# A change to a kernel

A Trainium2 kernel in Tile. Each change is traced through the code before it is run; then its result is given, and at the end why.

## The reference

~~~python
import numpy as np
import jax
import jax.numpy as jnp
def _softmax(x, axis=-1):
    return jax.nn.softmax(x, axis=axis)
def _gelu(x):
    return jax.nn.gelu(x, approximate=True)
def _silu(x):
    return jax.nn.silu(x)
def _sigmoid(x):
    return jax.nn.sigmoid(x)
def _layernorm(x, axis=-1, eps=1e-05):
    m = jnp.mean(x, axis=axis, keepdims=True)
    v = jnp.var(x, axis=axis, keepdims=True)
    return (x - m) / jnp.sqrt(v + eps)
def _scatter_add(tgt, idx, src, axis=0):
    return tgt.at[idx].add(src)
def _segment_sum(src, seg, n):
    return jax.ops.segment_sum(src, seg, n)
kernel_name = 'mk_prb_d1_jaxref_r8_6bbae1'
def setup_inputs(seed: int=0):
    np.random.seed(seed)
    _w = jnp.asarray
    def _L0_attn_setup():
        import jax, jax.numpy as jnp
        import numpy as np
        B, S, E = (4, 128, 128)
        H = 16
        D = E // H
        key = jax.random.key(seed)
        kx, kq, kk, kv, ko = jax.random.split(key, 5)
        scale = 1.0 / np.sqrt(2.0 * E)
        return {'x': jax.random.normal(kx, (B, S, E), dtype=jnp.float32), 'Wq': jax.random.normal(kq, (E, E), dtype=jnp.float32) * scale, 'Wk': jax.random.normal(kk, (E, E), dtype=jnp.float32) * scale, 'Wv': jax.random.normal(kv, (E, E), dtype=jnp.float32) * scale, 'Wo': jax.random.normal(ko, (E, E), dtype=jnp.float32) * scale}
    _L0_attn_in = _L0_attn_setup()
    def _L0_ffn_setup():
        import jax, jax.numpy as jnp
        import numpy as np
        S, B, H = (256, 1, 128)
        N_HEADS = 16
        HEAD_DIM = H // N_HEADS
        E, K, F = (8, 2, 256)
        EPS = 1e-05
        def layernorm(x, w, b):
            mu = jnp.mean(x, axis=-1, keepdims=True)
            var = jnp.mean(jnp.square(x - mu), axis=-1, keepdims=True)
            return (x - mu) * jax.lax.rsqrt(var + EPS) * w + b
        key = jax.random.key(seed)
        ks = jax.random.split(key, 8)
        std = 0.02
        return {'x': jax.random.normal(ks[0], (S, B, H), dtype=jnp.float32), 'ln1_w': jnp.ones((H,), jnp.float32), 'ln1_b': jnp.zeros((H,), jnp.float32), 'in_proj_w': jax.random.normal(ks[1], (3 * H, H), jnp.float32) * std, 'in_proj_b': jnp.zeros((3 * H,), jnp.float32), 'out_proj_w': jax.random.normal(ks[2], (H, H), jnp.float32) * std, 'out_proj_b': jnp.zeros((H,), jnp.float32), 'ln2_w': jnp.ones((H,), jnp.float32), 'ln2_b': jnp.zeros((H,), jnp.float32), 'router_w': jax.random.normal(ks[3], (E, H), jnp.float32) * std, 'w1': jax.random.normal(ks[4], (E, H, F), jnp.float32) * std, 'w2': jax.random.normal(ks[5], (E, F, H), jnp.float32) * std}
    _L0_ffn_in = _L0_ffn_setup()
    _d = {'L0_attn_x': _L0_attn_in['x'], 'L0_attn_Wq': _L0_attn_in['Wq'], 'L0_attn_Wk': _L0_attn_in['Wk'], 'L0_attn_Wv': _L0_attn_in['Wv'], 'L0_attn_Wo': _L0_attn_in['Wo'], 'L0_ffn_ln1_w': _L0_ffn_in['ln1_w'], 'L0_ffn_ln1_b': _L0_ffn_in['ln1_b'], 'L0_ffn_in_proj_w': _L0_ffn_in['in_proj_w'], 'L0_ffn_in_proj_b': _L0_ffn_in['in_proj_b'], 'L0_ffn_out_proj_w': _L0_ffn_in['out_proj_w'], 'L0_ffn_out_proj_b': _L0_ffn_in['out_proj_b'], 'L0_ffn_ln2_w': _L0_ffn_in['ln2_w'], 'L0_ffn_ln2_b': _L0_ffn_in['ln2_b'], 'L0_ffn_router_w': _L0_ffn_in['router_w'], 'L0_ffn_w1': _L0_ffn_in['w1'], 'L0_ffn_w2': _L0_ffn_in['w2']}
    _x0 = _d['L0_attn_x']
    _d['L0_attn_x'] = jax.random.normal(jax.random.fold_in(jax.random.key(seed), 1), (32, 256, 128), dtype=_x0.dtype)
    del _x0
    return _d
def reference(L0_attn_x, L0_attn_Wq, L0_attn_Wk, L0_attn_Wv, L0_attn_Wo, L0_ffn_ln1_w, L0_ffn_ln1_b, L0_ffn_in_proj_w, L0_ffn_in_proj_b, L0_ffn_out_proj_w, L0_ffn_out_proj_b, L0_ffn_ln2_w, L0_ffn_ln2_b, L0_ffn_router_w, L0_ffn_w1, L0_ffn_w2):
    def _L0_attn_ref(x, Wq, Wk, Wv, Wo):
        import jax, jax.numpy as jnp
        import numpy as np
        B, S, E = (4, 128, 128)
        H = 16
        D = E // H
        b, s, e = x.shape
        def split_heads(t):
            return t.reshape(b, s, H, D).transpose(0, 2, 1, 3)
        q = split_heads(x @ Wq)
        k = split_heads(x @ Wk)
        v = split_heads(x @ Wv)
        qc = q - q.mean(axis=-1, keepdims=True)
        kc = k - k.mean(axis=-1, keepdims=True)
        cov = jnp.einsum('bhsd,bhtd->bhst', qc, kc) / D
        q_var = jnp.var(q, axis=-1, ddof=1)
        k_var = jnp.var(k, axis=-1, ddof=1)
        var_comp = q_var[..., :, None] * k_var[..., None, :] / D
        scores = cov + var_comp
        attn = jax.nn.softmax(scores, axis=-1)
        out = jnp.einsum('bhst,bhtd->bhsd', attn, v)
        out = out.transpose(0, 2, 1, 3).reshape(b, s, e)
        return out @ Wo
    def _L0_ffn_ref(x, ln1_w, ln1_b, in_proj_w, in_proj_b, out_proj_w, out_proj_b, ln2_w, ln2_b, router_w, w1, w2):
        import jax, jax.numpy as jnp
        import numpy as np
        S, B, H = (256, 1, 128)
        N_HEADS = 16
        HEAD_DIM = H // N_HEADS
        E, K, F = (8, 2, 256)
        EPS = 1e-05
        def layernorm(x, w, b):
            mu = jnp.mean(x, axis=-1, keepdims=True)
            var = jnp.mean(jnp.square(x - mu), axis=-1, keepdims=True)
            return (x - mu) * jax.lax.rsqrt(var + EPS) * w + b
        s, b, h = x.shape
        hn = layernorm(x, ln1_w, ln1_b)
        qkv = hn @ in_proj_w.T + in_proj_b
        q, k, v = jnp.split(qkv, 3, axis=-1)
        q = q.reshape(s, b, N_HEADS, HEAD_DIM)
        k = k.reshape(s, b, N_HEADS, HEAD_DIM)
        v = v.reshape(s, b, N_HEADS, HEAD_DIM)
        scores = jnp.einsum('sbnd,tbnd->bnst', q, k) / np.sqrt(HEAD_DIM)
        causal = jnp.tril(jnp.ones((s, s), bool))
        scores = jnp.where(causal[None, None], scores, -jnp.inf)
        probs = jax.nn.softmax(scores, axis=-1)
        attn = jnp.einsum('bnst,tbnd->sbnd', probs, v).reshape(s, b, h)
        attn = attn @ out_proj_w.T + out_proj_b
        x1 = x + attn
        hn2 = layernorm(x1, ln2_w, ln2_b).reshape(s * b, h)
        logits = hn2 @ router_w.T
        rp = jax.nn.softmax(logits, axis=-1)
        topw, topi = jax.lax.top_k(rp, K)
        gates = jnp.sum(jax.nn.one_hot(topi, E, dtype=hn2.dtype) * topw[..., None], axis=1)
        hmid = jax.nn.gelu(jnp.einsum('th,ehf->tef', hn2, w1), approximate=False)
        y = jnp.einsum('tef,efh->th', hmid * gates[:, :, None], w2)
        return x1 + y.reshape(s, b, h)
    x = L0_attn_x
    xn = _layernorm(x, axis=-1)
    x = x + _L0_attn_ref(xn, L0_attn_Wq, L0_attn_Wk, L0_attn_Wv, L0_attn_Wo) + _L0_ffn_ref(xn, L0_ffn_ln1_w, L0_ffn_ln1_b, L0_ffn_in_proj_w, L0_ffn_in_proj_b, L0_ffn_out_proj_w, L0_ffn_out_proj_b, L0_ffn_ln2_w, L0_ffn_ln2_b, L0_ffn_router_w, L0_ffn_w1, L0_ffn_w2)
    return x
_drawn_inputs = setup_inputs
def setup_inputs(seed=0):
    import zlib
    import numpy as np
    out = dict(_drawn_inputs(seed))
    spreads = {'L0_ffn_ln1_w': (1.0, 0.6),
     'L0_ffn_ln1_b': (0.0, 0.8),
     'L0_ffn_in_proj_b': (0.0, 0.643),
     'L0_ffn_out_proj_b': (0.0, 0.1),
     'L0_ffn_ln2_w': (1.0, 0.6),
     'L0_ffn_ln2_b': (0.0, 0.8)}
    factors = {'L0_attn_Wq': 8.0,
     'L0_attn_Wk': 8.0,
     'L0_attn_Wv': 3.477,
     'L0_attn_Wo': 3.471,
     'L0_ffn_in_proj_w': 5.426,
     'L0_ffn_out_proj_w': 3.585,
     'L0_ffn_router_w': 8.0,
     'L0_ffn_w1': 8.0,
     'L0_ffn_w2': 8.0}
    for name, (base, spread) in spreads.items():
        noise = np.random.default_rng([zlib.crc32(name.encode()), seed]).standard_normal(out[name].shape)
        drawn = base * np.exp(spread * noise) if base else spread * noise
        out[name] = jnp.asarray(drawn.astype(out[name].dtype))
    for name, factor in factors.items():
        out[name] = (out[name] * factor).astype(out[name].dtype)
    return out
~~~

## The kernel

This version passes the check below. Parts that the changes do not touch are left out, as marked.

~~~python
import math
from contextlib import ExitStack
import numpy as np
import concourse.bass as bass
import concourse.tile as tile
from concourse import mybir
# ... lines 7 to 12 stand in the diff
AX = mybir.AxisListType
PSUM = bass.MemoryType.PSUM
P = 128
NB = 32
SEQ = 256
NH, HD = 16, 8
NE, FF = 8, 256
NCHUNK = 16
NTILE = 64
BLK = 256
NBLK = 2 * NTILE * P // BLK + NE - 1
ROW = P + 1
EPS = 1e-5
NEG = -1.0e30
C_ID = 0
C_PAD = C_ID + P
C_VAR = C_PAD + 2 * P
# ... lines 30 to 37 stand in the diff
C_BLK = C_ONES + P
C_BEFORE = C_BLK + NBLK
C_ALL = C_BEFORE + NE * NE
def constants():
    c = np.zeros((P, C_ALL), np.float32)
    c[:, C_ID:C_ID + P] = np.eye(P)
    for n in range(NH):
        g, m = n // 2 % 2, n // 4 * 2 + n % 2
        for d in range(HD):
            c[8 * n:8 * n + 8, C_PAD + g * P + 16 * m + d] -= 1.0 / HD
            c[8 * n + d, C_PAD + g * P + 16 * m + d] += 1.0
    for m in range(8):
        c[16 * m:16 * m + 8, C_VAR + 16 * m + 8] = 1.0 / (HD - 1)
        c[16 * m + 9, C_ONE9] = 1.0
# ... lines 52 to 58 stand in the diff
    c[:, C_ONES:C_ONES + P] = 1.0
    c[:, C_BLK:C_BLK + NBLK] = BLK * np.arange(NBLK)
    e = np.arange(NE)
    c[:, C_BEFORE:C_BEFORE + NE * NE] = (e[None, :] < e[:, None]).reshape(1, -1)
    return c
@with_exitstack
def block_kernel(
    ctx: ExitStack,
    tc: tile.TileContext,
    x: bass.AP,
    Wq: bass.AP,
    Wk: bass.AP,
    Wv: bass.AP,
    Wo: bass.AP,
# ... lines 73 to 81 left out
    w1: bass.AP,
    w2: bass.AP,
    consts: bass.AP,
    out: bass.AP,
):
    nc = tc.nc
    ctx.enter_context(nc.allow_non_contiguous_dma(reason="vectors over partitions"))
    xv = x.rearrange("s (i c k) e -> i c s k e", c=4, k=4)
    cp = ctx.enter_context(tc.tile_pool(name="cp", bufs=1))
    cst = cp.tile([P, C_ALL], F32, name="cst")
    nc.sync.dma_start(cst, consts)
    ident = cst[:, C_ID:C_ID + P]
    cpad = cst[:, C_PAD:C_PAD + 2 * P]
# ... lines 95 to 102 stand in the diff
    lg = cp.tile([P, NTILE, NE], F32, name="lg")
    dp = ctx.enter_context(tc.tile_pool(name="dp", bufs=1, space=bass.MemoryType.DRAM))
    resd = dp.tile([NB, SEQ, P], F32, name="resd")
    xsd = dp.tile([NBLK * BLK, ROW], F32, name="xsd")
    ysd = dp.tile([NBLK * BLK, P], F32, name="ysd")
    posd = dp.tile([NB, SEQ, 2], I32, name="posd")
    xsd_views = dram_disjoint_views(xsd, 2 * NTILE)
    rv = resd.rearrange("s (i c k) e -> i c s k e", c=4, k=4)
    vec = cp.tile([P, 7], F32, name="vec")
    for n, v in enumerate((ln1_w, ln1_b, ln2_w, ln2_b)):
        nc.gpsimd.dma_start(vec[:, n:n + 1], v.rearrange("(p o) -> p o", o=1))
    nc.gpsimd.dma_start(vec[:, 4:7], in_proj_b.rearrange("(t p) -> p t", p=P))
    l1w, l1b, l2w, l2b = (vec[:, n:n + 1] for n in range(4))
# ... lines 116 to 121 stand in the diff
    nc.vector.tensor_scalar(one9s, half, one9, None, ALU.mult)
    mhalf = cp.tile([P, 4, 1], F32, name="mhalf")
    nc.vector.memset(mhalf, -0.5)
    wv = cp.tile([P, P], F32, name="wv")
    wo = cp.tile([P, P], F32, name="wo")
    inT = cp.tile([P, 3, P], F32, name="inT")
# ... lines 128 to 133 stand in the diff
        opw = ld.tile([P, P], F32, name="opw")
        nc.scalar.dma_start(opw, out_proj_w)
        rw = ld.tile([NE, P], F32, name="rw")
        nc.scalar.dma_start(rw, router_w)
        qkw = ld.tile([P, 2, P], F32, name="qkw")
        nc.scalar.dma_start(qkw[:, 0, :], Wq)
        nc.scalar.dma_start(qkw[:, 1, :], Wk)
        nc.scalar.dma_start(wv, Wv)
        nc.scalar.dma_start(wo, Wo)
        pt = pld.tile([P, 4, P], F32, tag="pt", name="pt0")
# ... lines 144 to 151 stand in the diff
        nc.tensor.transpose(pt[:, 2, 0:NE], rw, ident[0:NE, 0:NE])
        qkT = ld.tile([P, 2, P], F32, name="qkT")
        nc.vector.tensor_copy(qkT, pt[:, 0:2, :])
        nc.vector.tensor_copy(rT, pt[:, 2, 0:NE])
        for n in range(2):
# ... lines 157 to 320 stand in the diff
    ) as b2, tc.tile_pool(name="c2", bufs=2) as c2, tc.tile_pool(
        name="psc", bufs=3, space=PSUM
    ) as psc, tc.tile_pool(name="pav", bufs=1, space=PSUM) as pav, tc.tile_pool(
        name="pb", bufs=1, space=PSUM
    ) as pb:
        NV = 3
        vaugs = []
        for n in range(NV):
            va = b1.tile([P, 2, NH, 32], F32, tag=f"va{n}", name=f"va{n}")
            nc.gpsimd.memset(va, 0.0)
            for h in range(2):
                nc.gpsimd.memset(
                    va.rearrange("p i (m h) d -> p (i m) h d", h=2)[:, :, h, 16 + h:17 + h], 1.0
                )
            vaugs.append(va)
        mts = []
        for n in range(2):
            mt = b1.tile([P, 2, P], F32, tag=f"mt{n}", name=f"mt{n}")
            nc.gpsimd.memset(mt, 0.0)
            mts.append(mt)
        NU = 2 * NB
        xs, ot, qas, kas, pps, sqs, exs, pos, oas, res = {}, {}, {}, {}, {}, {}, {}, {}, {}, {}
        def gather(s):
            xs[s] = b2.tile([P, SEQ], F32, tag="xs", name=f"xs{s}", bufs=3)
            nc.gpsimd.tensor_copy(xs[s].rearrange("p (i c k) -> p i c k", c=4, k=4), xs_all[:, :, :, :, s])
            res[s] = b2.tile([P, 2, P], F32, tag="res", name=f"res{s}", bufs=NB // 2 + 4)
            nc.sync.dma_start(res[s], resd[s].rearrange("(i t) e -> t i e", t=P))
        def values(s):
            pv = pb.tile([P, 2, P], F32, tag="pb", name=f"bv{s}")
            for ti in range(2):
                nc.tensor.matmul(pv[:, ti, :], xs[s][:, ti * P:(ti + 1) * P], wv, start=True, stop=True)
            vo = vaugs[s % NV].rearrange("p i (m h) d -> p (i m) h d", h=2)
            pi = pv.rearrange("p i (m h d) -> p (i m) h d", h=2, d=HD)
            for h in range(2):
                nc.scalar.copy(vo[:, :, h, 8 * h:8 * h + 8], pi[:, :, h])
        def project(u):
            s, g = divmod(u, 2)
            pps[u] = pp = pb.tile([P, 2, SEQ], F32, tag="pb", name=f"pp{u}")
# ... lines 359 to 362 left out
        def variances(u):
            pp = pps[u]
            nc.tensor.matmul(pp, cvar, sqs.pop(u), start=False, stop=True, skip_group_check=True)
            qas[u] = qa = b2.tile([P, SEQ], F32, tag="qa", name=f"qa{u}", bufs=4)
            nc.scalar.copy(qa, pp[:, 0, :])
        def keys(u):
            pp = pps.pop(u)[:, 1, :]
            kas[u] = ka = b2.tile([P, 2, SEQ], F32, tag="ka", name=f"ka{u}", bufs=4)
            nc.vector.tensor_scalar(ka[:, 0, :], pp, one9, half[:, 0:1], ALU.add, ALU.mult)
            nc.scalar.activation(ka[:, 1, :], pp, AF.Identity, bias=one9s[:, 1:2], scale=half[:, 1:2])
        def scores(t):
            sm, sT = [], []
            for x in range(2):
                if 0 <= t + LEAD + x < 8 * NU:
                    y = t + LEAD + x
                    sm.append((y, psc.tile([P, 2, SEQ], F32, tag="sm", name=f"sm{y}")))
                if 0 <= t + x < 8 * NU:
                    y = t + x
                    sT.append((y, psc.tile([P, 2, SEQ], F32, tag="sT", name=f"sT{y}")))
            for i in range(2):
                for y, sc in sm:
                    u, h, r = y // 8, y // 4 % 2, 32 * (y % 4)
                    nc.tensor.matmul(
                        sc[:, i, :], qas[u][r:r + 32, i * P:(i + 1) * P], kas[u][r:r + 32, h, :],
                        start=True, stop=True,
                    )
                for y, sc in sT:
                    u, h, r = y // 8, y // 4 % 2, 32 * (y % 4)
                    nc.tensor.matmul(
                        sc[:, i, :], kas[u][r:r + 32, h, i * P:(i + 1) * P], qas[u][r:r + 32, :],
                        start=True, stop=True,
                    )
            for y, sc in sm:
                o = 32 * (y % 4) + 16 * (y // 4 % 2) + 9
                nc.vector.tensor_reduce(mts[y // 8 % 2][:, :, o:o + 1], sc, AX.X, ALU.max, negate=True)
            for y, sc in sT:
                exs[y] = b2.tile([P, 2, SEQ], F32, tag="ex", name=f"ex{y}", bufs=10)
                nc.scalar.activation(exs[y], sc, AF.Exp, scale=1.0 / HD)
        def lessen(u):
            pm_ = pb.tile([P, 2, P], F32, tag="pb", name=f"pm{u}")
            for si in range(2):
                nc.tensor.transpose(pm_[:, si, :], mts[u % 2][:, si, :], ident)
            nc.vector.tensor_tensor(qas[u], qas[u], pm_.rearrange("p i s -> p (i s)"), ALU.add)
        def weigh(u, h):
            s, g = divmod(u, 2)
            if h == 0:
                pos[u] = pav.tile([P, SEQ], F32, tag="pav", name=f"pav{u}")
            for ti in range(2):
                for j in range(4):
                    nc.tensor.matmul(
                        pos[u][32 * j:32 * j + 32, :],
                        vaugs[s % NV][:, ti, 4 * j + 2 * g + h, :],
                        exs[8 * u + 4 * h + j][:, ti, :],
                        start=(h == 0 and ti == 0),
                        stop=(h == 1 and ti == 1),
                    )
            if h == 1:
                oas[u] = b2.tile([P, SEQ], F32, tag="oa", name=f"oa{u}")
                nc.scalar.copy(oas[u], pos.pop(u))
        def divide(u):
            s, g = divmod(u, 2)
            pt = pav.tile([P, 2, P], F32, tag="pav", name=f"pt{u}")
            oa = oas.pop(u)
            for si in range(2):
                nc.tensor.transpose(pt[:, si, :], oa[:, si * P:(si + 1) * P], ident)
            ptv = pt.rearrange("p i (j r) -> p (i j) r", r=32)
            den = b2.tile([P, 8, 2], F32, tag="den", name=f"den{u}")
            nc.vector.reciprocal(den, ptv[:, :, 16:18])
            if g == 0:
                ot[s] = b2.tile([P, 2, P], F32, tag="ot", name=f"ot{s}")
            nc.vector.tensor_tensor(
                ot[s].rearrange("p i (j g h d) -> p (i j) g h d", g=2, h=2, d=HD)[:, :, g],
                ptv[:, :, 0:16].rearrange("p a (h d) -> p a h d", d=HD),
                den.unsqueeze(3).to_broadcast([P, 8, 2, HD]),
                ALU.mult,
            )
        def turn(s):
            pt = pb.tile([P, 2, P], F32, tag="pb", name=f"po{s}")
            o = ot.pop(s)
            for si in range(2):
                nc.tensor.transpose(pt[:, si, :], o[:, si, :], ident)
            oT = b2.tile([P, SEQ], F32, tag="oT", name=f"boT{s}")
            nc.vector.tensor_copy(oT, pt.rearrange("p i s -> p (i s)"))
            return oT
        def close(s, oT):
            py = pb.tile([P, 2, P], F32, tag="pb", name=f"py{s}")
            for i in range(2):
                nc.tensor.matmul(py[:, i, :], oT[:, i * P:(i + 1) * P], wo, start=True, stop=True)
            nc.vector.tensor_tensor(res[s], res[s], py, ALU.add)
# ... lines 452 to 456 left out
        io = iota.unsqueeze(1).to_broadcast(all8)
        def over8(ap):
            return ap.to_broadcast(all8)
        def first_max(src, m, oh):
            t = gt["t"]
            yield nc.vector.tensor_reduce(m, src, AX.X, ALU.max)
            yield nc.vector.tensor_tensor(t, src, over8(m), ALU.is_equal)
            yield nc.vector.tensor_tensor(t, t, io, ALU.mult)
            yield nc.vector.tensor_reduce(gt["m"], t, AX.X, ALU.min)
            yield nc.vector.tensor_tensor(oh, io, over8(gt["m"]), ALU.is_equal)
        def route():
# ... lines 468 to 471 left out
            yield nc.vector.tensor_reduce(m, lg, AX.X, ALU.max)
            yield nc.vector.tensor_tensor(lg, lg, over8(m), ALU.subtract)
            yield nc.scalar.activation(lg, lg, AF.Exp)
            yield nc.vector.tensor_reduce(m, lg, AX.X, ALU.add)
            yield nc.vector.reciprocal(m, m)
            yield nc.vector.tensor_tensor(lg, lg, over8(m), ALU.mult)
            yield from first_max(lg, g1, oh1)
            yield nc.vector.scalar_tensor_tensor(lg, oh1, -2.0, lg, ALU.mult, ALU.add)
            yield from first_max(lg, g2, oh2)
            a, b = r_tile("cnt0", NTILE, NE), r_tile("cnt1", NTILE, NE)
            yield nc.vector.tensor_tensor(a, oh1, oh2, ALU.add)
            d = 1
            while d < NTILE:
                yield nc.vector.tensor_tensor(b[:, d:], a[:, d:], a[:, 0:NTILE - d], ALU.add)
# ... lines 486 to 489 left out
            nc.tensor.matmul(pc[:, 0, :], cst[:, C_TRI:C_TRI + P], a[:, NTILE - 1, :], start=True, stop=True)
            nc.tensor.matmul(pc[:, 1, :], cst[:, C_ONES:C_ONES + P], a[:, NTILE - 1, :], start=True, stop=True)
            n8 = r_tile("n8", 2, NE)
            yield nc.vector.tensor_copy(n8, pc)
            cmp1 = r_tile("cmp1", NE, NBLK)
            blks = cst[:, C_BLK:C_BLK + NBLK]
            yield nc.vector.tensor_tensor(
                cmp1,
                n8[:, 1, :].unsqueeze(2).to_broadcast([P, NE, NBLK]),
                blks.unsqueeze(1).to_broadcast([P, NE, NBLK]),
# ... lines 500 to 502 left out
            yield nc.vector.tensor_reduce(nb, cmp1, AX.X, ALU.add)
            yield nc.vector.tensor_scalar(nb, nb, float(BLK), None, ALU.mult)
            cmp2 = r_tile("cmp2", NE, NE)
            before = cst[:, C_BEFORE:C_BEFORE + NE * NE].rearrange("p (a b) -> p a b", b=NE)
            yield nc.vector.tensor_tensor(
                cmp2, before, nb.rearrange("p e o -> p o e").to_broadcast([P, NE, NE]), ALU.mult
            )
            base = r_tile("base", NE, 1)
            yield nc.vector.tensor_reduce(base, cmp2, AX.X, ALU.add)
            yield nc.vector.tensor_tensor(nb, base, nb, ALU.add)
            yield nc.vector.tensor_tensor(
                cmp1.rearrange("p e n -> p (e n)").rearrange("p (n e) -> p n e", e=NE),
                blks.unsqueeze(2).to_broadcast([P, NBLK, NE]),
                nb.rearrange("p e o -> p o e").to_broadcast([P, NBLK, NE]),
                ALU.is_ge,
            )
            eb = r_tile("eb", NBLK, 1)
            yield nc.vector.tensor_reduce(
                eb, cmp1.rearrange("p e n -> p (e n)").rearrange("p (n e) -> p n e", e=NE), AX.X, ALU.add
            )
            ebi = r_tile("ebi", NBLK, 1, dt=I32)
            yield nc.vector.tensor_scalar(ebi, eb, float(NE - 1), None, ALU.min)
            yield nc.vector.tensor_tensor(
                n8[:, 0, :], n8[:, 0, :], base.rearrange("p e o -> p (e o)"), ALU.add
            )
            yield nc.vector.tensor_scalar(n8[:, 0, :], n8[:, 0, :], -1.0, None, ALU.add)
            yield nc.vector.tensor_tensor(a, a, n8[:, 0:1, :].to_broadcast(all8), ALU.add)
            posi = r_tile("posi", NTILE, 2, dt=I32)
            for n, oh in enumerate((oh1, oh2)):
                yield nc.vector.tensor_tensor(oh, oh, a, ALU.mult)
                yield nc.vector.tensor_reduce(m, oh, AX.X, ALU.add)
# ... lines 534 to 544 left out
            for n in range(2):
                yield nc.gpsimd.tensor_copy(zx[:, :, P:ROW], gt[f"g{n + 1}"])
                for k in range(NTILE):
                    yield nc.gpsimd.indirect_dma_start(
                        xsd_views[n * NTILE + k],
                        bass.IndirectOffsetOnAxis(ap=posi[:, k, n:n + 1], axis=0),
                        zx[:, k, :],
                        None,
                    )
        xb, wb, hb, yb = {}, {}, {}, {}
        def fetch(n):
            xb[n] = c2.tile([P, 2, ROW], F32, tag="xb", name=f"xb{n}", bufs=5)
            nc.sync.dma_start(xb[n], xsd[n * BLK:(n + 1) * BLK].rearrange("(p j) w -> p j w", j=2))
            e = nc.sync.value_load(gt["ebi"][0:1, n, :], min_val=0, max_val=NE - 1)
            w1b = c2.tile([P, FF], F32, tag="w1b", name=f"w1b{n}", bufs=5)
            w2b = c2.tile([P, 2, P], F32, tag="w2b", name=f"w2b{n}", bufs=5)
# ... lines 561 to 563 left out
        def enter(n):
            px = psc.tile([P, 2, P], F32, tag="sT", name=f"px{n}")
            for j in range(2):
                nc.tensor.transpose(px[:, j, :], xb[n][:, j, 0:P], ident)
            hb[n] = c2.tile([P, BLK], F32, tag="xT", name=f"xT{n}")
            nc.scalar.activation(
                hb[n], px.rearrange("p j t -> p (j t)"), AF.Identity, bias=l2b, scale=l2w
            )
        def hidden(n):
            ph = psc.tile([P, 2, BLK], F32, tag="sm", name=f"ph{n}")
            xT = hb.pop(n)
            for f in range(2):
                nc.tensor.matmul(ph[:, f, :], wb[n][0][:, f * P:(f + 1) * P], xT, start=True, stop=True)
            yb[n] = c2.tile([P, 2, BLK], F32, tag="ge", name=f"ge{n}")
            nc.scalar.activation(yb[n], ph, AF.Gelu)
        def leave(n):
            pe = psc.tile([P, 2, P], F32, tag="sT", name=f"pe{n}")
            ge, w2b = yb.pop(n), wb.pop(n)[1]
# ... lines 582 to 586 left out
            ye = c2.tile([P, 2, P], F32, tag="ye", name=f"ye{n}", bufs=3)
            x = xb.pop(n)
            nc.vector.tensor_tensor(ye, pe, x[:, :, P:ROW].to_broadcast([P, 2, P]), ALU.mult)
            nc.sync.dma_start(ysd[n * BLK:(n + 1) * BLK].rearrange("(p j) h -> p j h", j=2), ye)
        def experts():
            for n in range(4):
                fetch(n)
            for n in range(-2, NBLK):
                if n >= 0 and n + 4 < NBLK:
                    fetch(n + 4)
                if n + 2 < NBLK:
                    enter(n + 2)
                if 0 <= n + 1 < NBLK:
# ... lines 600 to 602 left out
        def combine(ss):
            for n in range(2):
                for s in ss:
                    for ti in range(2):
                        yield nc.gpsimd.indirect_dma_start(
# ... lines 608 to 611 left out
                            compute_op=ALU.add,
                        )
            for s in ss:
                nc.sync.dma_start(out[s].rearrange("(i t) e -> t i e", t=P), res.pop(s))
        LEAD = 14
        oTs = {}
        todo = []
        done = 0
        def some(n):
            while n > 0 and todo:
                if next(todo[0], None) is None:
                    todo.pop(0)
                else:
                    n -= 1
        with tc.manual_schedule():
# ... lines 627 to 679 left out
def kernel(**inputs):
# ... lines 681 to 684 left out
    for name, a in [*((n, inputs[n]) for n in _INS), ("consts", constants())]:
        a = np.ascontiguousarray(a)
        arrays[f"in_{name}_dram"] = a
        args.append(nc.dram_tensor(f"in_{name}_dram", a.shape, mybir.dt.from_np(a.dtype), kind="ExternalInput").ap())
    args.append(nc.dram_tensor("out_0_dram", (NB, SEQ, P), F32, kind="ExternalOutput").ap())
# ... lines 690 to 693 left out
~~~

## The check

Each version is built for the chip and then run in the instruction-level simulator with its race detector on. The run must end, and the outputs must be finite and agree with the reference within bounds. A version can fail by a data race, a semaphore race, a deadlock, NaN or inf, wrong values, a read of memory that it has not written, or a refusal by the build. The simulator fills memory that was never written with NaN and refuses most reads of bytes that still belong to an earlier tile. Tile gives a tile its slot at its first write; tiles of one tag take their slots in the order in which the code first writes them, while other ready work may be reordered; a deadlock over slots is found when the kernel is built.

## Change 1, to the kernel above

~~~diff
--- before.py
+++ after.py
@@ -7,6 +7,7 @@
 from concourse._compat import with_exitstack
 from concourse.ap import dram_disjoint_views
 F32 = mybir.dt.float32
+BF16 = mybir.dt.bfloat16
 I32 = mybir.dt.int32
 AF = mybir.ActivationFunctionType
 ALU = mybir.AluOpType
@@ -30,8 +31,7 @@
 C_ONE9 = C_VAR + P
 C_HALF = C_ONE9 + 1
 C_M4 = C_HALF + 2
-C_MV = C_M4 + 4
-C_CAUSAL = C_MV + P
+C_CAUSAL = C_M4 + 4
 C_IOTA = C_CAUSAL + 32
 C_TRI = C_IOTA + NE
 C_ONES = C_TRI + P
@@ -52,7 +52,6 @@
     p = np.arange(P)
     c[p, C_HALF + (p // 16) % 2] = 1.0
     c[p, C_M4 + (p // 8) % 4] = 1.0
-    c[:, C_MV:C_MV + P] = (p[:, None] // 32) == ((p[None, :] // 8) % 4)
     c[:, C_CAUSAL:C_CAUSAL + 32] = np.where(np.arange(32)[None, :] <= (p % 32)[:, None], 0.0, NEG)
     c[:, C_IOTA:C_IOTA + NE] = np.arange(NE) - NE
     c[:, C_TRI:C_TRI + P] = p[:, None] < p[None, :]
@@ -95,8 +94,6 @@
     cvar = cst[:, C_VAR:C_VAR + P]
     one9 = cst[:, C_ONE9:C_ONE9 + 1]
     half = cst[:, C_HALF:C_HALF + 2]
-    maskv = cst[:, C_MV:C_MV + P]
-    causal = cst[:, C_CAUSAL:C_CAUSAL + 32]
     iota = cst[:, C_IOTA:C_IOTA + NE]
     xnT = cp.tile([P, NCHUNK, 512], F32, name="xnT")
     zx = cp.tile([P, NTILE, ROW], F32, name="zx")
@@ -116,6 +113,10 @@
     bq, bk, bv = (vec[:, n:n + 1] for n in range(4, 7))
     bout = cp.tile([P, P], F32, name="bout")
     nc.gpsimd.dma_start(bout, out_proj_b.partition_broadcast(P))
+    identb = cp.tile([P, P], BF16, name="identb")
+    nc.vector.tensor_copy(identb, ident)
+    causalb = cp.tile([P, 32], BF16, name="causalb")
+    nc.vector.tensor_copy(causalb, cst[:, C_CAUSAL:C_CAUSAL + 32])
     bk4 = cp.tile([P, 4], F32, name="bk4")
     nc.vector.tensor_scalar(bk4, cst[:, C_M4:C_M4 + 4], bk, None, ALU.mult)
     one9s = cp.tile([P, 2], F32, name="one9s")
@@ -128,6 +129,15 @@
     outT = cp.tile([P, P], F32, name="outT")
     rT = cp.tile([P, NE], F32, name="rT")
     wqk = cp.tile([P, 2, 2, P], F32, name="wqk")
+    axs = ExitStack()
+    ax = axs.enter_context(tc.tile_pool(name="ax", bufs=7))
+    def load(i):
+        xt = ax.tile([P, 4, P], F32, tag="xt", name=f"xt{i}")
+        for c in range(4):
+            nc.sync.dma_start(xt[32 * c:32 * c + 32], xv[i, c])
+        return xt
+    AHEAD = 5
+    xts = {i: load(i) for i in range(AHEAD)}
     with tc.tile_pool(name="ld", bufs=1) as ld, tc.tile_pool(name="pld", bufs=2, space=PSUM) as pld:
         ipw = ld.tile([P, 3, P], F32, name="ipw")
         nc.scalar.dma_start(ipw, in_proj_w.rearrange("(t p) e -> p t e", p=P))
@@ -144,8 +154,17 @@
         for n in range(3):
             nc.tensor.transpose(pt[:, n, :], ipw[:, n, :], ident)
         nc.tensor.transpose(pt[:, 3, :], opw, ident)
-        nc.vector.tensor_copy(inT, pt[:, 0:3, :])
+        nc.vector.tensor_copy(inT[:, 0:2, :], pt[:, 0:2, :])
+        nc.vector.tensor_copy(
+            inT[:, 2, :].rearrange("p (j g d) -> p j g d", j=4, g=4),
+            pt[:, 2, :].rearrange("p (g j d) -> p j g d", j=4, g=4),
+        )
         nc.vector.tensor_copy(outT, pt[:, 3, :])
+        bvs = ld.tile([P, P], F32, name="bvs")
+        nc.vector.tensor_copy(bvs, bv.to_broadcast([P, P]))
+        pbo = pld.tile([P, P], F32, tag="pt", name="pbo")
+        nc.tensor.matmul(pbo, bvs, outT, start=True, stop=True)
+        nc.vector.tensor_tensor(bout, bout, pbo, ALU.add)
         pt = pld.tile([P, 4, P], F32, tag="pt", name="pt1")
         nc.tensor.transpose(pt[:, 0, :], qkw[:, 0, :], ident)
         nc.tensor.transpose(pt[:, 1, :], qkw[:, 1, :], ident)
@@ -157,164 +176,226 @@
             pw = pld.tile([P, 2 * P], F32, tag="pt", name=f"pw{n}")
             nc.tensor.matmul(pw, qkT[:, n, :], cpad, start=True, stop=True)
             nc.vector.tensor_copy(wqk[:, n].rearrange("p g m -> p (g m)"), pw)
-    def norm_stats(pool, src, tag, i):
-        st = pool.tile([P, 4, 6], F32, tag="st", name=f"st{tag}{i}")
-        mv = pool.tile([P, 4, 2], F32, tag="mv", name=f"mv{tag}{i}")
-        for k in range(4):
-            nc.vector.bn_stats(st[:, k, :], src[:, k, :])
-            nc.vector.bn_aggr(mv[:, k, :], st[:, k, :])
-        rs = pool.tile([P, 4, 1], F32, tag="rs", name=f"rs{tag}{i}")
-        nc.gpsimd.tensor_scalar(rs, mv[:, :, 1:2], EPS, None, ALU.add)
-        nc.gpsimd.tensor_tensor(rs, rs, mhalf, ALU.pow)
-        return mv, rs
-    def normalise(dst, src, mv, rs):
-        for k in range(4):
-            nc.vector.tensor_scalar(
-                dst[:, k, :], src[:, k, :], mv[:, k, 0:1], rs[:, k, :], ALU.subtract, ALU.mult
-            )
-    with tc.tile_pool(name="a2", bufs=2) as a2, tc.tile_pool(
+    with tc.tile_pool(name="a1", bufs=1) as a1, tc.tile_pool(name="a2", bufs=2) as a2, tc.tile_pool(
         name="pm", bufs=4, space=PSUM
-    ) as pm, tc.tile_pool(name="psc", bufs=2, space=PSUM) as psc:
+    ) as pm, tc.tile_pool(name="psc", bufs=1, space=PSUM) as psc:
+        kbs, vs, vbs = [], [], []
+        for n in range(2):
+            v = a1.tile([P, 4, 4, 4, HD + 1], F32, tag=f"v{n}", name=f"v{n}")
+            nc.gpsimd.memset(v.rearrange("p k j g d -> p (k j g) d")[:, :, HD:HD + 1], 1.0)
+            vs.append(v)
+            vb = a1.tile([P, 4, 4, 4, 4 * (HD + 1)], F32, tag=f"vb{n}", name=f"vb{n}")
+            nc.gpsimd.memset(vb, 0.0)
+            vbs.append(vb)
+        zero = a1.tile([P, NBLK * BLK * ROW // P // 6], F32, tag="zero", name="zero")
+        nc.gpsimd.memset(zero, 0.0)
+        xsz = xsd.rearrange("(p n r) w -> n p (r w)", p=P, n=1)[0].rearrange("p (n w) -> n p w", n=6)
+        for n in range(6):
+            nc.gpsimd.dma_start(xsz[n], zero)
+        rss, r2s, mvs, xns, zns, xbs, hTs, qTs, kbt, scs, prs, pTs, pps, os, oTs, x1s = ({} for _ in range(16))
+        def stats(src, tag, i):
+            st = a2.tile([P, 4, 6], F32, tag="st", name=f"st{tag}{i}")
+            mv = a2.tile([P, 4, 2], F32, tag=f"mv{tag}", name=f"mv{tag}{i}")
+            for k in range(4):
+                nc.vector.bn_stats(st[:, k, :], src[:, k, :])
+                nc.vector.bn_aggr(mv[:, k, :], st[:, k, :])
+            rs = a2.tile([P, 4, 1], F32, tag=f"rs{tag}", name=f"rs{tag}{i}")
+            nc.gpsimd.tensor_scalar(rs, mv[:, :, 1:2], EPS, None, ALU.add)
+            nc.gpsimd.tensor_tensor(rs, rs, mhalf, ALU.pow)
+            return mv, rs
+        def norms(i):
+            xt = xts[i]
+            mv, rs = stats(xt, "a", i)
+            r2 = a2.tile([P, 4, 1], F32, tag="r2", name=f"r2{i}")
+            nc.gpsimd.tensor_tensor(r2, rs, rs, ALU.mult)
+            nc.gpsimd.tensor_tensor(r2, r2, mv[:, :, 1:2], ALU.mult)
+            nc.gpsimd.tensor_scalar(r2, r2, EPS, None, ALU.add)
+            nc.gpsimd.tensor_tensor(r2, r2, mhalf, ALU.pow)
+            xn = a2.tile([P, 4, P], F32, tag="xn", name=f"xn{i}")
+            for k in range(4):
+                nc.vector.tensor_scalar(
+                    xn[:, k, :], xt[:, k, :], mv[:, k, 0:1], rs[:, k, :], ALU.subtract, ALU.mult
+                )
+            zn = a2.tile([P, 4, P], F32, tag="zn", name=f"zn{i}")
+            nc.gpsimd.tensor_tensor(zn, xn, r2.to_broadcast([P, 4, P]), ALU.mult)
+            xb = a2.tile([P, 4, P], F32, tag="xb", name=f"xb{i}", bufs=5)
+            nc.gpsimd.tensor_tensor(xb, xn, bout.unsqueeze(1).to_broadcast([P, 4, P]), ALU.add)
+            xns[i], zns[i], xbs[i] = xn, zn, xb
         def transposed(src, tag, i):
             pt = pm.tile([P, 4, P], F32, tag="pm", name=f"pt{tag}{i}")
             for k in range(4):
                 nc.tensor.transpose(pt[:, k, :], src[:, k, :], ident)
             return pt.rearrange("p k t -> p (k t)")
-        def load(i):
-            xt = a2.tile([P, 4, P], F32, tag="xt", name=f"xt{i}", bufs=3)
-            for c in range(4):
-                nc.sync.dma_start(xt[32 * c:32 * c + 32], xv[i, c])
-            return xt
-        def front(i, xt):
-            mv, rs = norm_stats(a2, xt, "a", i)
-            xn = a2.tile([P, 4, P], F32, tag="xn", name=f"xn{i}")
-            normalise(xn, xt, mv, rs)
-            nc.scalar.copy(xnT[:, i, :], transposed(xn, "a", i))
-            mv, rs = norm_stats(a2, xn, "b", i)
-            zn = a2.tile([P, 4, P], F32, tag="zn", name=f"zn{i}", bufs=1)
-            normalise(zn, xn, mv, rs)
-            hT = a2.tile([P, 512], F32, tag="hT", name=f"hT{i}", bufs=1)
-            nc.scalar.activation(hT, transposed(zn, "b", i), AF.Identity, bias=l1b, scale=l1w)
-            nc.gpsimd.tensor_tensor(xn, xn, bout.unsqueeze(1).to_broadcast([P, 4, P]), ALU.add)
-            pq = pm.tile([P, 512], F32, tag="pm", name=f"pq{i}")
-            nc.tensor.matmul(pq, inT[:, 0, :], hT, start=True, stop=True)
-            qT = a2.tile([P, 512], F32, tag="qT", name=f"qT{i}")
-            nc.scalar.activation(qT, pq, AF.Identity, bias=bq, scale=1.0)
+        def turn_in(i):
+            nc.scalar.copy(xnT[:, i, :], transposed(xns.pop(i), "a", i))
+            hTs[i] = a2.tile([P, 512], F32, tag="hT", name=f"hT{i}")
+            nc.scalar.activation(hTs[i], transposed(zns.pop(i), "b", i), AF.Identity, bias=l1b, scale=l1w)
+        def project_in(i):
+            hT = hTs.pop(i)
             pk = pm.tile([P, 512], F32, tag="pm", name=f"pk{i}")
             nc.tensor.matmul(pk, inT[:, 1, :], hT, start=True, stop=True)
-            kb = a2.tile([P, 4, 512], F32, tag="kb", name=f"kb{i}")
+            kb = kbt[i] = a2.tile([P, 4, 512], F32, tag="kb", name=f"kb{i}")
             for j in range(4):
                 m = cst[:, C_M4 + j:C_M4 + j + 1]
                 if j % 2:
                     nc.scalar.activation(kb[:, j, :], pk, AF.Identity, bias=bk4[:, j:j + 1], scale=m)
                 else:
                     nc.vector.tensor_scalar(kb[:, j, :], pk, bk, m, ALU.add, ALU.mult)
-            vb = a2.tile([P, 4, 4, P], F32, tag="vb", name=f"vb{i}")
+            pq = pm.tile([P, 512], F32, tag="pm", name=f"pq{i}")
+            nc.tensor.matmul(pq, inT[:, 0, :], hT, start=True, stop=True)
+            qTs[i] = a2.tile([P, 512], F32, tag="qT", name=f"qT{i}")
+            nc.scalar.activation(qTs[i], pq, AF.Identity, bias=bq, scale=1.0)
+            pv = pm.tile([P, 4, P], F32, tag="pm", name=f"pv{i}")
             for k in range(4):
-                pv = pm.tile([P, 4, P], F32, tag="pm", name=f"pv{i}_{k}")
-                hr = a2.tile([P, 4, 4, 32], F32, tag="hr", name=f"hr{i}_{k}")
-                nc.scalar.copy(
-                    hr,
-                    hT[:, k * P:(k + 1) * P]
-                    .rearrange("p (c t) -> p c t", t=32)
-                    .unsqueeze(2)
-                    .to_broadcast([P, 4, 4, 32]),
+                nc.tensor.matmul(pv[:, k, :], hT[:, k * P:(k + 1) * P], inT[:, 2, :], start=True, stop=True)
+            v, vb = vs[i % 2], vbs[i % 2]
+            nc.scalar.copy(
+                v.rearrange("p k j g d -> p (k j g) d")[:, :, 0:HD],
+                pv.rearrange("p k (a d) -> p (k a) d", d=HD),
+            )
+            vf = v.rearrange("p k j g d -> p k j (g d)")
+            for c in range(4):
+                for j in range(4):
+                    nc.sync.dma_start(
+                        vb[32 * j:32 * j + 32, :, c, j, :], vf[32 * c:32 * c + 32, :, j, :]
+                    )
+        def scores(i):
+            qT, kb = qTs.pop(i), kbt.pop(i)
+            sc = scs[i] = [psc.tile([P, 4, P], F32, tag=f"sc{g}", name=f"sc{i}_{g}") for g in range(4)]
+            for g in range(4):
+                nc.tensor.matmul(
+                    sc[g].rearrange("p k (j t) -> p (k j) t", t=32),
+                    identb,
+                    causalb.unsqueeze(1).to_broadcast([P, 16, 32]),
+                    start=True,
+                    stop=True,
                 )
-                for c in range(4):
-                    nc.tensor.matmul(
-                        pv[:, c, :],
-                        hr[:, c].rearrange("p j t -> p (j t)"),
-                        inT[:, 2, :],
-                        start=True,
-                        stop=True,
-                    )
-                nc.vector.tensor_tensor(
-                    vb[:, k], pv, maskv.unsqueeze(1).to_broadcast([P, 4, P]), ALU.mult
-                )
-            return xn, qT, kb, vb
-        def attention(i, qT, kb, vb):
-            po = pm.tile([P, 4, P], F32, tag="pm", name=f"po{i}")
-            for gp in range(2):
-                sc = psc.tile([P, 2, 4, P], F32, tag="sc", name=f"sc{i}_{gp}")
-                for k in range(4):
-                    for gi in range(2):
-                        r = 32 * (2 * gp + gi)
+            for k in range(4):
+                for g in range(4):
+                    r = 32 * g
+                    for c in range(4):
+                        o = k * P + 32 * c
+                        nc.tensor.matmul(
+                            sc[g][32 * c:32 * c + 32, k, :],
+                            qT[r:r + 32, o:o + 32],
+                            kb[r:r + 32, :, o:o + 32],
+                            start=False,
+                            stop=True,
+                            skip_group_check=True,
+                        )
+            prs[i] = [a2.tile([P, 2, 16, 32], F32, tag=f"pr{h}", name=f"pr{i}_{h}") for h in range(2)]
+        def exponents(i, g):
+            s = scs[i][g].rearrange("p k (j t) -> p (k j) t", t=32)
+            pr = prs[i][g // 2]
+            mx = a2.tile([P, 16, 1], F32, tag="mx", name=f"mx{i}_{g}")
+            nc.vector.tensor_reduce(mx, s, AX.X, ALU.max)
+            nc.vector.tensor_tensor(pr[:, g % 2], s, mx.to_broadcast([P, 16, 32]), ALU.subtract)
+            if g % 2:
+                nc.scalar.activation(pr, pr, AF.Exp, scale=1.0 / math.sqrt(HD))
+        def turn_weights(i, g):
+            pT = a2.tile([P, 512], F32, tag="pT", name=f"pT{i}_{g}", bufs=5)
+            pr = prs[i][g // 2][:, g % 2].rearrange("p (k j) t -> p k (j t)", k=4)
+            nc.scalar.copy(pT, transposed(pr, f"p{g}_", i))
+            pTs[i, g] = pT
+        def weigh(i):
+            vb = vbs[i % 2].rearrange("p k c j (g d) -> p k c g j d", g=4)
+            pps[i] = []
+            for h in range(2):
+                po = pm.tile([P, 2, 4, 4, HD + 1], F32, tag="pm", name=f"po{i}_{h}")
+                pps[i].append(po)
+                for k in range(2):
+                    for g in range(4):
                         for c in range(4):
-                            o = k * P + 32 * c
+                            o = (2 * h + k) * P + 32 * c
                             nc.tensor.matmul(
-                                sc[32 * c:32 * c + 32, gi, k, :],
-                                qT[r:r + 32, o:o + 32],
-                                kb[r:r + 32, :, o:o + 32],
+                                po[32 * c:32 * c + 32, k, g],
+                                pTs[i, g][:, o:o + 32],
+                                vb[:, 2 * h + k, c, g],
                                 start=True,
                                 stop=True,
                             )
-                s1 = a2.tile([P, 32, 32], F32, tag="s1", name=f"s1{i}_{gp}")
-                nc.vector.tensor_tensor(
-                    s1,
-                    sc.rearrange("p g k (j t) -> p (g k j) t", t=32),
-                    causal.unsqueeze(1).to_broadcast([P, 32, 32]),
-                    ALU.add,
-                )
-                mx = a2.tile([P, 32, 1], F32, tag="mx", name=f"mx{i}_{gp}")
-                nc.vector.tensor_reduce(mx, s1, AX.X, ALU.max)
-                nc.vector.tensor_tensor(s1, s1, mx.to_broadcast([P, 32, 32]), ALU.subtract)
-                pr = a2.tile([P, 32, 32], F32, tag="pr", name=f"pr{i}_{gp}")
-                nc.scalar.activation(pr, s1, AF.Exp, scale=1.0 / math.sqrt(HD))
-                sm = a2.tile([P, 32, 1], F32, tag="sm", name=f"sm{i}_{gp}")
-                nc.vector.tensor_reduce(sm, pr, AX.X, ALU.add)
-                nc.vector.reciprocal(sm, sm)
-                nc.vector.tensor_tensor(pr, pr, sm.to_broadcast([P, 32, 32]), ALU.mult)
-                prf = pr.rearrange("p (g k j) t -> p g k (j t)", g=2, k=4)
-                for gi in range(2):
-                    g = 2 * gp + gi
-                    pT = a2.tile([P, 512], F32, tag="pT", name=f"pT{i}_{g}")
-                    nc.scalar.copy(pT, transposed(prf[:, gi], f"p{g}_", i))
-                    for k in range(4):
-                        for c in range(4):
-                            o = k * P + 32 * c
-                            nc.tensor.matmul(
-                                po[32 * g:32 * g + 32, k, 32 * c:32 * c + 32],
-                                vb[:, k, c, 32 * g:32 * g + 32],
-                                pT[:, o:o + 32],
-                                start=True,
-                                stop=True,
-                            )
-            oT = a2.tile([P, 4, P], F32, tag="oT", name=f"oT{i}", bufs=1)
-            nc.vector.tensor_scalar(oT, po, bv, None, ALU.add)
-            return oT
-        def back(i, xt, xn, oT):
+            for g in range(4):
+                del pTs[i, g]
+        def divide(i):
+            o = os[i] = a2.tile([P, 4, P], F32, tag="o", name=f"o{i}")
+            ov = o.rearrange("p (h k) (a d) -> p h (k a) d", h=2, d=HD)
+            for h, po in enumerate(pps.pop(i)):
+                pf = po.rearrange("p k g j d -> p (k g j) d")
+                den = a2.tile([P, 32, 1], F32, tag="den", name=f"aden{i}_{h}")
+                nc.vector.reciprocal(den, pf[:, :, HD:HD + 1])
+                nc.vector.tensor_tensor(ov[:, h], pf[:, :, 0:HD], den.to_broadcast([P, 32, HD]), ALU.mult)
+        def turn_out(i):
+            oTs[i] = a2.tile([P, 512], F32, tag="oT", name=f"oT{i}", bufs=1)
+            nc.scalar.copy(oTs[i], transposed(os.pop(i), "o", i))
+        def project_out(i):
+            oT = oTs.pop(i)
             px = pm.tile([P, 4, P], F32, tag="pm", name=f"px{i}")
             for k in range(4):
-                nc.tensor.matmul(px[:, k, :], oT[:, k, :], outT, start=True, stop=True)
-            x1 = a2.tile([P, 4, P], F32, tag="x1", name=f"x1{i}")
-            nc.vector.tensor_tensor(x1, px, xn, ALU.add)
+                nc.tensor.matmul(px[:, k, :], oT[:, k * P:(k + 1) * P], outT, start=True, stop=True)
+            x1 = x1s[i] = a2.tile([P, 4, P], F32, tag="x1", name=f"x1{i}")
+            nc.vector.tensor_tensor(x1, px, xbs.pop(i), ALU.add)
+            mvs[i], rss[i] = stats(x1, "c", i)
+            xt = xts.pop(i)
             nc.gpsimd.tensor_tensor(xt, xt, x1, ALU.add)
             for c in range(4):
                 nc.sync.dma_start(rv[i, c], xt[32 * c:32 * c + 32])
-            mv, rs = norm_stats(a2, x1, "c", i)
-            z = zx[:, 4 * i:4 * i + 4, 0:P]
-            normalise(z, x1, mv, rs)
+        def normalise(i):
+            x1, mv, rs = x1s.pop(i), mvs.pop(i), rss.pop(i)
+            for k in range(4):
+                nc.vector.tensor_scalar(
+                    zx[:, 4 * i + k, 0:P], x1[:, k, :], mv[:, k, 0:1], rs[:, k, :], ALU.subtract, ALU.mult
+                )
+        def turn_normed(i):
             h2 = a2.tile([P, 512], F32, tag="h2", name=f"h2{i}")
-            nc.scalar.activation(h2, transposed(z, "c", i), AF.Identity, bias=l2b, scale=l2w)
+            nc.scalar.activation(
+                h2, transposed(zx[:, 4 * i:4 * i + 4, 0:P], "c", i), AF.Identity, bias=l2b, scale=l2w
+            )
+            return h2
+        def logits(i, h2):
             pl = pm.tile([P, 4, NE], F32, tag="pm", name=f"pl{i}")
             for k in range(4):
                 nc.tensor.matmul(pl[:, k, :], h2[:, k * P:(k + 1) * P], rT, start=True, stop=True)
             nc.vector.tensor_copy(lg[:, 4 * i:4 * i + 4, :], pl)
-        xts = {0: load(0), 1: load(1)}
-        made = {0: front(0, xts[0])}
-        zero = a2.tile([P, NBLK * BLK * ROW // P // 6], F32, tag="zero", name="zero", bufs=1)
-        nc.gpsimd.memset(zero, 0.0)
-        xsz = xsd.rearrange("(p n r) w -> n p (r w)", p=P, n=1)[0].rearrange("p (n w) -> n p w", n=6)
-        for n in range(6):
-            nc.gpsimd.dma_start(xsz[n], zero)
-        for i in range(NCHUNK):
-            if i + 1 < NCHUNK:
-                made[i + 1] = front(i + 1, xts[i + 1])
-            xn, qT, kb, vb = made.pop(i)
-            oT = attention(i, qT, kb, vb)
-            back(i, xts.pop(i), xn, oT)
-            if i + 2 < NCHUNK:
-                xts[i + 2] = load(i + 2)
+        def chunk(i):
+            return 0 <= i < NCHUNK
+        with tc.manual_schedule():
+            for i in range(-3, NCHUNK + 2):
+                if chunk(i + 2):
+                    turn_in(i + 2)
+                if chunk(i - 1):
+                    turn_out(i - 1)
+                if chunk(i):
+                    turn_weights(i, 0)
+                    turn_weights(i, 1)
+                if chunk(i + 2):
+                    project_in(i + 2)
+                if chunk(i - 1):
+                    project_out(i - 1)
+                if chunk(i):
+                    turn_weights(i, 2)
+                    turn_weights(i, 3)
+                if chunk(i + 3):
+                    norms(i + 3)
+                if chunk(i + AHEAD):
+                    if i + AHEAD not in xts:
+                        xts[i + AHEAD] = load(i + AHEAD)
+                if chunk(i - 1):
+                    normalise(i - 1)
+                if chunk(i + 1):
+                    scores(i + 1)
+                h2 = turn_normed(i - 2) if chunk(i - 2) else None
+                if chunk(i + 1):
+                    for g in range(3):
+                        exponents(i + 1, g)
+                if chunk(i):
+                    weigh(i)
+                    divide(i)
+                if chunk(i + 1):
+                    exponents(i + 1, 3)
+                    del scs[i + 1]
+                if h2 is not None:
+                    logits(i - 2, h2)
+    axs.close()
     xs_all = xnT.rearrange("p i (k c s) -> p i c k s", k=4, c=4)
     with tc.tile_pool(name="r1", bufs=1) as r1, tc.tile_pool(name="b1", bufs=1) as b1, tc.tile_pool(
         name="b2", bufs=2
~~~

### Trace

1. Hunks in order.
 - A BF16 name is added. `C_MV` and its constant, `maskv` and `causal` go, and later offsets shift.
 - `identb` [P,P] and `causalb` [P,32] in bf16 are added.
 - Pool `ax` (bufs=7), `load`, and five early loads are added.
 - `inT[:, 2]` is permuted to (j g d), and `bv` is folded into `bout` through `bvs` and `pbo`.
 - Phase A is rewritten: pool `a1` with two `v`, two `vb` and `zero`; pool `a2`; `pm` bufs=4; `psc` bufs=1 with tags sc0..sc3; stages placed under `tc.manual_schedule()`.
 - `axs.close()` follows.

2. Constants. C_M4=515, C_CAUSAL=519, C_IOTA=551, C_TRI=559, C_ONES=687, C_BLK=815, NBLK=71, C_BEFORE=886, C_ALL=950. The removed mask has no remaining printed user, since the `vb` multiply went with it.

3. PSUM. `pm` takes 4 banks, and sc0..sc3 are each [P,4,P] F32 = 2048 B, 4 banks. That makes 8. `po` is 2*4*4*9*4 = 1152 B, inside one bank.

4. SBUF is near the limit, so it is added in bytes, rounding to 32.
 - cp: cst 3808, xnT 32768, zx 33024, lg 2048, vec 32, bout 512, identb 256, causalb 64, bk4/one9s/mhalf 96, wv+wo 1024, inT 1536, outT 512, rT 32, wqk 2048. Sum 77760.
 - ax: 14336. a1: v 4608, vb 18432, zero 12224, sum 35264.
 - a2: xn 4096, zn 4096, xb 10240, hT 4096, kb 16384, qT 4096, pr 16384, pT 10240, o 4096, oT 2048, x1 4096, h2 4096, small tiles about 896. Sum 84864.
 - Total 212224 against about 212,800, roughly the 208 KiB usable size the Trainium skill's SBUF page gives. It fits by about 600 B, apart from any tile in unprinted lines.

5. Does the mask survive in the scores? Per g, `identb` with `causalb` writes all 128 partitions and 16*32 = 512 columns with start=True. This yields causalb[p,t], because the products of 0 and -1e30 are zero. The 16 products per bank follow with start=False. The Trainium skill's PSUM page says a matmul without `first_mm` adds where the bit is set, and the mask write set every bit of the bank. Masked entries stay near -1e30 and exp gives 0. Closed.

6. Do row tiles collide? The score matmul for g uses rows 32g and writes only `sc[g]`, its own bank. The mask matmul spans all rows. In `weigh` K is 128 and only column tiles differ. No two row tiles meet in a bank.

7. Layout of V. `pv[:, k, (j g d)]` goes to `v[p,k,j,g,0:8]`, with column 8 equal to 1.0. DMA puts `vf[32c+t, k, j, :]` at `vb[32j+t, k, c, j, :]`; other blocks keep the memset zero. `pT` has partitions (j,t), so the output [32 queries, j, 9] holds each head's numerator and denominator. `o` gets column 32g+8j+d, natural head order, matching `outT`. The shapes [32,4,36] on both DMA sides agree.

8. Bias. With softmax weights summing to one, adding bv to V adds bv to the output. `pbo[m,n]` = sum_k bv[k]·outT[k,n] is added to `bout` before `xb` reads it. Correct.

9. Is the second norm right? zn = xn·(rs²·var+EPS)^-0.5, and xn has variance rs²·var and mean zero. Right.

10. Slots under the manual order, trip i = 0.
 - xt: 0..4 live, load(5) makes 6 of 7. In a later trip project_out(i-1) retires one first.
 - xb: 0..3 live, 4 of 5.
 - kb and qT: kb(0) was consumed by scores(0) in trip -1. project_in(2) writes while kb(1) is live, 2 of 2.
 - pr(1) is written by exponents after turn_weights(0,0..3). sc(1) follows exponents(0,3) of trip -1.
 - pT: four live of 5.
 - x1 and its `c` statistics are read in the same trip.
 - pm: each tile's evacuation is on ACT or DVE and needs no later PE instruction. `po` takes two of four.
 No cycle appears.

11. The two V buffers are not pool-rotated; they are chosen by index, so rotation must be counted separately. `project_in` has `v, vb = vs[i % 2], vbs[i % 2]`, and `weigh` has `vb = vbs[i % 2].rearrange(...)`. Is chunk i's content still there when `weigh(i)` reads?
 - Trip -2: project_in(0) fills vbs[0].
 - Trip -1: project_in(1) fills vbs[1]; weigh(-1) is skipped.
 - Trip 0: `if chunk(i + 2): project_in(i + 2)` calls project_in(2), which copies into vs[0] and sends 16 DMAs into vbs[0]. Only later in the same trip comes `weigh(i)` = weigh(0), which reads vbs[0].
 The read comes after the overwrite in the code, and nothing read the old content before it. Tile takes dependencies from the written order, so weigh(0) waits for those DMAs and gets chunk 2's values.

12. Middle trip 7: project_in(9) writes vbs[1], then weigh(7) reads vbs[1] with chunk 9's values. Trip 13: project_in(15) writes vbs[1], weigh(13) reads chunk 15. Trips 14 and 15 have no project_in, so weigh(14) and weigh(15) read their own. Fourteen of sixteen chunks combine their own probabilities with the values of other batch columns.

13. Could this be a race or a bad read instead? All accesses go through tiles that Tile tracks, with RAW, WAR and WAW edges. The blocks are written, the off-diagonal ones by memset. Everything is finite, and the denominator comes from the ones column, so it stays correct. Only numerators are wrong.

14. Size. The columns are independent random tokens, so the attention output of those chunks is unrelated to the right one. It enters x1, the residual, the second norm, routing and the experts. A tolerance would not cover this.

15. Weighing. The space margin is thin but positive, the mask accumulation and the layouts close, and no slot cycle appears. The fault of step 11 holds on every schedule: two V buffers against a distance of two chunks with the write placed before the read. The forecast is finite outputs with wrong values.

Verdict before the run: it gives wrong values (chance of passing: 4 in 100).

### Result

The version gave wrong values.

~~~text
output 0 (32, 256, 128): relative error 5.746e-01 (under 2e-2 is asked for); farthest at (7, 204, 44): 22.617286682128906 for -22.69078826904297
~~~

## Trying a fix

Step 11 found it. Output 0's farthest entry, (7, 204, 44), has sequence position 204, hence chunk 204 // 16 = 12; weigh(12) read chunk 14's values. The overwrite must follow the read; a third vb costs 9216 B against about 600 B, so project_in(i + 2) moves behind weigh(i).

~~~diff
--- before.py
+++ after.py
@@ -368,6 +368,4 @@
                     turn_weights(i, 0)
                     turn_weights(i, 1)
-                if chunk(i + 2):
-                    project_in(i + 2)
                 if chunk(i - 1):
                     project_out(i - 1)
@@ -391,4 +389,6 @@
                     weigh(i)
                     divide(i)
+                if chunk(i + 2):
+                    project_in(i + 2)
                 if chunk(i + 1):
                     exponents(i + 1, 3)
~~~

weigh(i) now reads vbs[i % 2] before project_in(i + 2) refills it. Chunk i's V arrives in trip i-2, and scores(i+1) still uses q and k from trip i-1, so kb and qT stay within two slots. hT is used in its own trip, and both po tiles are evacuated before the new pm tiles. No space is added. What remains is a numerical or layout fault hidden by the first. Chance of passing: 90 in 100.

The patched version passed the check.

The pass confirms that writing `vbs[i % 2]` behind `weigh(i)` cures the fault; the patched version was not run on a chip. "The overwrite must follow the read" holds only while there are two `vb` tiles: a third with `vbs[i % 3]` would also do by the code's order, with `zero` cut into smaller pieces for room. The patch gives up placing `project_in(i + 2)` among the `turn_weights` calls; the lead of two chunks stays.

## Why change 1 failed

The rule comes from the code's order: a tile that is picked by index holds what the last write before the read put there, and Tile only makes the read wait for that write. A lead of two chunks, written before the read, needs three tiles; written after the read, it needs two. Before the change `vb` was a fresh tile of tag "vb" in pool `a2` for each chunk, made by `front(i + 1)` with a lead of one, so the pool's own rotation protected the content.

On a chip. The deciding rule comes from the code's order. A chip would compute the same wrong values.

The trace in hindsight. The forecast was right, and steps 11 and 12 decided it. Step 4 holds on a recount: "vb 18432" is two tiles of 4·4·4·36·4 = 9216 B, "zero 12224" is 71·256·129/128/6 = 3053 elements or 12212 B before rounding, and the small tiles (`st`, `mv`, `rs`, `r2`, `mx`, `den`) come to exactly 896 B. The margin of about 600 B therefore follows from the printed tiles, and the build accepted the version. Step 10's "project_out(i-1) retires one first" is right for xt. The first result settles the doubts over space and slot cycles for that build, since the simulator ran to the end. Layout, mask and bias (steps 5, 7, 8) are borne out by the patched version, which passes and leaves them unchanged.

To carry over. When a kernel is re-staged so that a producer runs several chunks ahead, check each buffer picked by `i % n` by hand: n must exceed the lead wherever the write stands before the read in the trip, and must be at least the lead where the write stands after it.
